# A change to a kernel

A Trainium2 kernel in Tile. Each change is traced through the code before it is run; then its result is given, and at the end why.

## The inputs

The reference program's inputs, by name, type and shape:

~~~text
x: float32 [2, 2048, 512]
ctx_1024: float32 [2, 77, 512]
mask_BxS2_ff1: float32 [2, 77]
g_xattn: float32 [2]
g_ffn: float32 [2]
L0_xattn_Wq: float32 [512, 512]
L0_xattn_bq: float32 [512]
L0_xattn_Wk: float32 [512, 512]
L0_xattn_bk: float32 [512]
L0_xattn_Wv: float32 [512, 512]
L0_xattn_bv: float32 [512]
L0_xattn_Wo: float32 [512, 512]
L0_xattn_bo: float32 [512]
L0_ffn_rhs: float32 [512, 512]
L1_xattn_Wq: float32 [1024, 512]
L1_xattn_Wk: float32 [1024, 512]
L1_xattn_Wv: float32 [1024, 512]
L1_xattn_Wo: float32 [512, 1024]
L1_xattn_bo: float32 [512]
L1_ffn_prototypes: float32 [32, 512]
L1_ffn_B: float32 [32, 16, 512]
L1_ffn_A: float32 [32, 512, 16]
L1_ffn_bias: float32 [32, 512]
L1_ffn_temp: float32 []
~~~

## The kernel

This version passes the check below. Parts that the changes do not touch are left out, as marked.

~~~python
import math
from contextlib import ExitStack
import numpy as np
import concourse.bacc as bacc
import concourse.bass as bass
import concourse.tile as tile
from concourse import bass_isa, bass_utils, mybir
from concourse._compat import with_exitstack
F16 = mybir.dt.float16
F32 = mybir.dt.float32
I32 = mybir.dt.int32
AF = mybir.ActivationFunctionType
ALU = mybir.AluOpType
AX = mybir.AxisListType
PSUM = bass.MemoryType.PSUM
DRAM = bass.MemoryType.DRAM
P = 128
D = 512
NB = 2
T = 2048
S = 77
H = 16
FL = H * S
NBLK = 10
FLP = NBLK * P
LO = FLP - P
MID = LO + FLP - FL
NT = NB * T // P
TPB = T // P
NE = 32
EPS = 1e-5
MAGIC = 12582912.0
LN15 = 15.0 * math.log(2.0)
BIG = 32768.0
G1 = [(0, 6), (6, 12), (12, 16)]
def blk_heads(b):
    lo = b * P
    hi = min(lo + P, FL) - 1
    return lo // S, hi // S + 1
def blk_rows(b):
    return min(P, FL - b * P)
class Unit:
    def __init__(self, base, begin=()):
        self.base, self.begin = base, tuple(begin)
class Life:
    def __init__(self, n, unit):
        self.n, self.unit, self.ops = n, unit, []
class Virt:
    def __init__(self, life, v, chain=()):
        self.life, self.v, self.chain = life, v, chain
    def real(self):
        x = self.life.unit.base
        for f, a, k in self.chain:
            x = getattr(x, f)(*a, **k)
        return x
    def _do(self, f, *a, **k):
        return Virt(self.life, getattr(self.v, f)(*a, **k), self.chain + ((f, a, k),))
    def __getitem__(self, i):
        return self._do("__getitem__", i)
    def rearrange(self, *a, **k):
        return self._do("rearrange", *a, **k)
    def unsqueeze(self, *a):
        return self._do("unsqueeze", *a)
    def broadcast_to(self, *a):
        return self._do("broadcast_to", *a)
    def bitcast(self, *a):
        return self._do("bitcast", *a)
    def __getattr__(self, n):
        return getattr(self.v, n)
def real(v):
    return v.real() if isinstance(v, Virt) else v
class Clock:
    HOP = 0.0
    hot = False
    slack, infl = 0.0, 1.0
    SAME = {"PE": 0.0, "DVE": 0.127, "ACT": 0.143, "POOL": 0.096, "DMA": 0.0}
    OTHER = {"PE": 0.2, "DVE": 0.15, "ACT": 0.15, "POOL": 0.09, "DMA": 0.0}
    def __init__(self):
        self.free = {e: [[0.0, 1e9]] for e in ("PE", "DVE", "ACT", "POOL", "PORT")}
        self.acc, self.end, self.prog, self.warm, self.floor, self.dmas = {}, 0.0, [], 3.4, 0.0, []
        self.ops, self.last, self.log = [], [], []
        self.all, self.units, self.needs = [], {}, {}
    def life(self, cls, unit):
        f = Life(len(self.all), unit)
        f.cls = cls
        self.all.append(f)
        return Virt(f, unit.base)
    def touched(self, ap):
        n, lo, hi, p0, p1 = self.span(ap)
        return [a[6] for q in self.acc.get(n, ()) for a in q if lo < a[1] and hi > a[0]]
    @staticmethod
    def span(ap):
        d = list(ap.ap)
        size = 2 if ap.dtype == F16 else 4
        off, p0, p1 = ap.offset, 0, 1
        if ap.space != DRAM:
            row, n = d.pop(0)
            p0, off = divmod(off, row)
            p1 = p0 + n
        return ap.tensor.name, off * size, (off + sum((n - 1) * s for s, n in d) + 1) * size, p0, p1
    def busy(self, t):
        return max([a[4] for q in self.acc.get(t.tensor.name, ()) for a in q], default=0.0)
    def when(self, ap):
        n, lo, hi, p0, p1 = self.span(ap)
        return max([a[4] for q in self.acc.get(n, ()) for a in q if lo < a[1] and hi > a[0]], default=0.0)
    def ready(self, me, rd, wr, deps=None, acc=None):
        t, acc = self.floor, self.acc if acc is None else acc
        for sp, w in [(s, False) for s in rd] + [(s, True) for s in wr]:
            n, slo, shi, sp0, sp1 = sp
            qs = acc.get(n, ())
            for q in qs if w else qs[:1]:
                for lo, hi, p0, p1, e, g, i in q:
                    if lo < shi and hi > slo and p0 < sp1 and p1 > sp0:
                        hop = self.SAME[g] if g == me else self.OTHER[g] + self.HOP
                        if e + hop > t:
# ... lines 116 to 119 left out
    def spans(self, me, reads, writes):
        rd, wr = [self.span(v) for v in reads], [self.span(v) for v in writes]
        return rd, [(wr[0][0], 0, 2048, 0, P)] if me == "PE" else wr
    @staticmethod
    def own(views, spans):
        return [(f"~{v.life.n}", *s[1:]) if isinstance(v, Virt) else s for v, s in zip(views, spans)]
    def probe(self, stages, reads, writes):
        eng, cost, port = stages[0]
        t = self.ready(eng, *self.spans(eng, reads, writes))
        return self.fit(self.free, eng, t, cost, port)[1] + cost
    def queue(self, t, issue, move):
        q = self.dmas
        i = len(q)
        while i and q[i - 1][0] >= t:
            i -= 1
        while True:
            h = max(t, q[i - 1][0] + q[i - 1][1] if i else 0.0)
            d = max(h + issue[1] + issue[2], q[i - 1][3] if i else 0.0)
            if i == len(q) or (h + issue[1] <= q[i][0] and d + move[1] <= q[i][2]):
                break
            i += 1
# ... lines 141 to 143 left out
    def seek(gaps, t, cost):
        i = len(gaps) - 1
        while i and gaps[i - 1][1] >= t + cost:
            i -= 1
        while max(gaps[i][0], t) + cost > gaps[i][1]:
            i += 1
        return i, max(gaps[i][0], t)
    def fit(self, free, me, t, cost, port):
        while True:
            i, f = self.seek(free[me], t, cost)
            if not port:
                return [(me, i)], f
            j, g = self.seek(free["PORT"], f, cost)
            if g <= f:
                return [(me, i), ("PORT", j)], f
            t = g
    @staticmethod
    def take(gaps, i, first, cost):
        s, e = gaps[i]
        gaps[i : i + 1] = [g for g in ([s, first], [first + cost, e]) if g[1] - g[0] > 0.03]
    def place(self, order, edges, back):
        n = len(self.ops)
        start, end, eng = [0.0] * n, [0.0] * n, [""] * n
        free, self.dmas, warm, sel = {e: [[0.0, 1e9]] for e in ("PE", "DVE", "ACT", "POOL", "PORT")}, [], 3.4, self.sel
        same, other = self.SAME, {e: v + self.HOP for e, v in self.OTHER.items()}
        for i in order:
            alts = self.ops[i][0]
            st = alts[0][0]
            pre = edges[i]
            if len(st) > 1:
                t = 0.0
                for j in pre:
                    g = eng[j]
                    e = end[j] + other[g] if not back else end[j] + other["DMA"]
                    if e > t:
                        t = e
                if back:
                    (a, ca, ga), (b, cb, gb) = st
                    start[i], end[i] = self.queue(t + gb, (b, cb, ga), (a, ca, 0.0))
                else:
                    start[i], end[i] = self.queue(t, *st)
                eng[i] = "DMA"
                continue
            best = None
            for k, (st, late, _) in enumerate(alts):
                me, cost, port = st[0]
                t = 0.0
                for j in pre:
                    g = eng[j]
                    e = end[j] + (same[me] if g == me else other[me] if back else other[g])
                    if e > t:
                        t = e
                gaps = free[me]
                if me == "PE" and not back:
                    if t > gaps[-1][0] + 2.0:
                        warm = t + 3.4
                    if max(gaps[-1][0], t) < warm and not self.hot:
                        cost *= 2
                q, f = self.fit(free, me, t, cost, port)
                v = f + cost + late * cost
                if best is None or v < best[0]:
                    best = (v, k, me, q, f, cost)
            _, sel[i], me, q, f, cost = best
            for g, k in q:
                self.take(free[g], k, f, cost)
            start[i], end[i], eng[i] = f, f + cost, me
        return start, end
    def chains(self, start, end):
        more, by = {}, {}
        for f in self.all:
            by.setdefault(id(f.unit), []).append((min(start[i] for i in f.ops), f.n, f))
        for us in self.units.values():
            for u in us:
                q = sorted(by.get(id(u), ()))
                if q:
                    for i in u.begin:
                        for j in q[0][2].first:
                            more.setdefault(j, set()).add(i)
                for (_, _, f), (_, _, g) in zip(q, q[1:]):
                    for i in f.final:
                        for j in g.first:
                            more.setdefault(j, set()).add(i)
        return more
    def share(self, start, end):
        for c, us in self.units.items():
            at = {id(u): max([end[i] for i in u.begin], default=0.0) for u in us}
            fs = sorted(((min(start[i] for i in f.ops), f.n, f) for f in self.all if f.cls == c))
            for t, _, f in fs:
                u = min(us, key=lambda u: at[id(u)])
                if at[id(u)] > t:
                    return False
                f.unit = u
                at[id(u)] = max(end[i] for i in f.ops)
        return True
    def refine(self, rounds):
        n = len(self.ops)
        self.sel = [0] * n
        base = [set(d) for _, d in self.ops]
        for f in self.all:
            mine = set(f.ops)
            f.first = [i for i in f.ops if not base[i] & mine]
            into = {j for i in f.ops for j in base[i]}
            f.final = [i for i in f.ops if i not in into]
        last = self.last
        start = [q[0] for q in self.prog]
        best = (1e9,)
        for r in range(rounds):
            old = [f.unit for f in self.all]
            if r and not self.share(start, last):
                for f, u in zip(self.all, old):
                    f.unit = u
            more = self.chains(start, last)
            pred = [list(d | more.get(i, set())) for i, d in enumerate(base)]
            succ = [[] for _ in range(n)]
            for i, d in enumerate(pred):
                for j in d:
                    succ[j].append(i)
            order = sorted(range(n), key=lambda i: (-last[i], -i))
            _, me = self.place(order, succ, True)
            order = sorted(range(n), key=lambda i: (-me[i], i))
            start, last = self.place(order, pred, False)
            best = min(best, (max(last), len(self.log), start, list(self.sel), [f.unit for f in self.all]))
            self.log.append(max(last))
        for f, u in zip(self.all, best[4]):
            f.unit = u
        return best[0], best[2], best[3]
    def add(self, fn, stages, reads, writes, order, alts=None):
        alts = [([(e, c * (1.0 if e == "PE" else self.infl), g) for e, c, g in s], late, f)
                for s, late, f in alts or [(stages, 0.0, fn)]]
        stages = alts[0][0]
        me = stages[-1][0]
# ... lines 275 to 278 left out
        self.ready(me, vr, vw, deps, self.needs)
        if len(stages) > 1:
            first, t = self.queue(t, *stages)
        else:
            eng, cost, port = stages[0]
            gaps = self.free[eng]
            if eng == "PE":
                s = gaps[-1][0]
                if t > s + 2.0:
                    self.warm = t + 3.4
                if max(s, t) < self.warm and not self.hot:
                    cost *= 2
            at, first = self.fit(self.free, eng, t, cost, port)
            for g, k in at:
                self.take(self.free[g], k, first, cost)
                if len(self.free[g]) > 80:
                    del self.free[g][0]
            t = first + cost
        i = len(self.prog)
        for f in {v.life for v in reads + writes if isinstance(v, Virt)}:
            f.ops.append(i)
        for acc, ss in ((self.acc, (rd, wr)), (self.needs, (vr, vw))):
            for sp, w in [(s, False) for s in ss[0]] + [(s, True) for s in ss[1]]:
                q = acc.setdefault(sp[0], ([], []))
                if w:
                    for k in range(2):
                        q[k][:] = [a for a in q[k] if not (sp[1] <= a[0] and a[1] <= sp[2] and sp[3] <= a[2] and a[3] <= sp[4])]
                q[0 if w else 1].append((*sp[1:], t, me, i))
        self.ops.append((alts, deps))
        self.last.append(t)
        self.end = max(self.end, t)
        self.prog.append((first, len(self.prog), fn, order, stages[0][:2]))
def _cols(ap):
    n = 1
    for s in ap.shape[1:]:
        n *= s
    return n
class Engine:
    def __init__(self, e, name, clock):
        self.e, self.name, self.clock = e, name, clock
    def __getattr__(self, op):
        f = getattr(self.e, op)
        def call(*a, **k):
            outs, ins = self.parts(a, k)
            self.clock.add(lambda: f(*map(real, a), **{n: real(v) for n, v in k.items()}), self.stages(op, outs, ins, ALU.pow in a), ins, outs, self.name)
        return call
    @staticmethod
    def parts(a, k):
        aps = [v for v in a if hasattr(v, "tensor")]
        kws = {n: v for n, v in k.items() if hasattr(v, "tensor")}
        outs = [kws.pop(n) for n in ("out", "accum_out") if n in kws]
        if "out" not in k and aps:
            outs.insert(0, aps.pop(0))
        return outs, aps + list(kws.values())
    def stages(self, op, outs, ins, power=False):
        o = outs[0]
        n = _cols(o)
        if "dma" in op:
            tr = "transpose" in op
            b = n * o.shape[0] * (2 if o.dtype == F16 else 4)
            run = min(list(v.ap)[-1][1] * (2 if v.dtype == F16 else 4) for v in (o, ins[0]))
            return [("HWDGE", 0.62 if tr else 0.45, 0.65),
                    ("DMA", 0.875e-3 * n if tr else b / (300e3 if run >= 512 else 150e3),
                     (1.4 if tr else 1.7) + self.clock.slack)]
        nm = self.name
        if nm == "PE":
            f32 = ins[0].dtype == F32
            return [(nm, max((4 if f32 else 1) * n * 0.4167e-3 + 0.0037, 1.75e-3 * _cols(ins[0]) if f32 else 0.027), 0.0)]
        ni = max([n] + [_cols(v) for v in ins])
        ptr = sum(1 for v in ins[1:] if _cols(v) == 1)
        ps = any(v.space == PSUM for v in ins)
        if nm == "ACT":
            return [(nm, 0.095 + ni * 0.833e-3 + 0.093 * (ptr + (len(outs) > 1)) - 0.045 * ps, 0.0)]
        inner = [v for v in ins if v.space != PSUM and _cols(v) > 1]
        if nm == "DVE":
            c, two = 1.04e-3, o.space != PSUM and not ps and n > 1
            fast = op in ("tensor_copy", "tensor_scalar")
            if fast and two:
                c = 0.52e-3
            if op == "memset":
                c = 0.52e-3 if o.dtype == F16 else 1.04e-3
            if op == "reciprocal":
                c = 6.25e-3
            port = (fast and two) or (op in ("tensor_tensor", "scalar_tensor_tensor") and len(inner) > 1)
            return [(nm, 0.08 + ni * c + 0.06 * ptr + 0.05 * ps, float(port))]
        if op == "partition_all_reduce":
            return [(nm, 0.6 + ni * 6.3e-3, 1.0)]
        bc = any(s == 0 for v in ins for s, _ in list(v.ap)[1:])
        c = (1.66e-3 if bc else 1.9e-3 if o.dtype == F16 else 2.08e-3) if op == "tensor_tensor" else (0.82e-3 if o.dtype == F16 else 0.86e-3) if op == "memset" else 0.9e-3
        b = 0.46 + 0.17 * n if power else 0.26
        return [(nm, b + ni * c, float(op != "memset"))]
def first_of(choices, *a):
    alts = []
    for e, op, late in choices:
        outs, ins = e.parts(a, {})
        st = e.stages(op, outs, ins)
        alts.append((st, late, lambda f=getattr(e.e, op): f(*map(real, a))))
    c = e.clock
    best = min(range(len(alts)), key=lambda i: c.probe(alts[i][0], ins, outs) + alts[i][1] * alts[i][0][0][1])
    st, late, fn = alts.pop(best)
    alts.insert(0, (st, late, fn))
    c.add(fn, st, ins, outs, choices[best][0].name, alts)
@with_exitstack
def flamingo(ctx: ExitStack, tc: tile.TileContext, I, out):
    nc = tc.nc
    opt = dict(first=(11, 10, 3, 4, 3),carve=('uuuu', 'utt'),bufs=(11, 11, 4, 5, 4, 2),pol=(9, 0, 0.2, 0, -0.5),pr=(10, 0, 5, 5, 0, 0, 0, 0),keep=5,bias=(1,0.6,1),win=-1,bonus=(0, 0, 0, -2),load='wk0 wv0 wk1_0 wq0 wk1_1 wo0 rhs wv1_1 wq1_1 wq1_0 wv1_0 wo1_0 wo1_1 At Bt',l1=1,res=(0, 1),ref=8,lat=(.05,.1,1),whole=(6,1,1,0,0))
    opt.update(I.get("_opt", {}))
    ck = Clock()
    ck.hot = opt.get("hot", False)
    ck.HOP, ck.slack, ck.infl = opt.get("lat", (0.18, 0.0, 1.0))
    V, SC, G, PE, SY = (Engine(e, n, ck) for e, n in (
        (nc.vector, "DVE"), (nc.scalar, "ACT"), (nc.gpsimd, "POOL"), (nc.tensor, "PE"), (nc.sync, "SP")))
    bias_ = opt.get("bias", (0.0, 0.0, 0.0))
    def tt(*a):
        first_of(((V, "tensor_tensor", bias_[0]), (G, "tensor_tensor", 0.0)), *a)
    def cpy(*a):
        first_of(((V, "tensor_copy", bias_[1]), (SC, "copy", 0.0)), *a)
    def zero(t):
        first_of(((V, "memset", bias_[2]), (G, "memset", 0.0)), t, 0.0)
    cp = ctx.enter_context(tc.tile_pool(name="cp", bufs=1))
    pp = ctx.enter_context(tc.tile_pool(name="pp", bufs=1))
    dr = ctx.enter_context(tc.tile_pool(name="dr", bufs=1, space=DRAM))
    psp = ctx.enter_context(tc.tile_pool(name="psp", bufs=1, space=PSUM))
    banks = [psp.tile([P, 512], F32, tag=f"bank{i}", name=f"bank{i}") for i in range(8)]
    dvb = banks.pop()
    banks = [Unit(b) for b in banks]
    ck.units["bank"] = list(banks)
    def ct(name, shape, dt=F32):
        return cp.tile(shape, dt, tag=name, name=name)
    def mm(but=None):
        t = min((b for b in banks if but is None or b is not but.life.unit), key=lambda b: ck.busy(b.base))
        banks.remove(t)
        banks.append(t)
        return ck.life("bank", t)
    slots, LIVES = {}, ("u", "E", "pp", "pt")
    gone = []
    def slot_pool(tag, shape, dt, n):
        slots[tag] = {"free": [], "shape": shape, "dt": dt, "left": n, "n": 0}
    def acq(tag, keep=0):
        r = slots[tag]
        while r["left"] + len(r["free"]) <= keep:
            yield False
        if r["left"]:
            r["left"] -= 1
            r["n"] += 1
            t = cp.tile(r["shape"], r["dt"], tag=f"{tag}_{r['n']}", name=f"{tag}_{r['n']}")
# ... lines 425 to 427 left out
        elif tag in LIVES:
            t = min(r["free"], key=lambda u: ck.when(u.base))
            r["free"].remove(t)
        else:
            t = min(r["free"], key=ck.when)
            r["free"] = [q for q in r["free"] if q is not t]
            return t
        return ck.life(tag, t)
    def add(tag, t, begin=()):
        n_ = len(ck.prog)
        if tag == "pp":
            V.memset(t[:, FL:], 0.0)
        u = Unit(t, list(begin) + list(range(n_, len(ck.prog))))
        ck.units.setdefault(tag, []).append(u)
        return u
    def rel(tag, t):
        slots[tag]["free"].append(t.life.unit if tag in LIVES else t)
    def carve(t, tags):
        flat = t.rearrange("p a n -> p (a n)")
        o = 0
        for g in tags:
            g = {"u": "u", "E": "E", "p": "pp", "t": "pt"}[g]
            n = {"u": D, "E": FL, "pp": FLP // 2, "pt": FLP // 2}[g]
            v = flat[:, o : o + n]
            o += n
            begin = ck.touched(v)
            if g == "pp":
                v = f16v(v)
            elif g == "pt":
                v = f16v(v).rearrange("p (a n) -> p a n", n=P)
            slots[g]["free"].append(add(g, v, begin))
    def until(*names):
        while not all(sw.get(n) for n in names):
            yield False
    def f16v(t):
        return t.bitcast(F16)
    nx, nu, ne, npp, npt, nw = opt.get("bufs", (10, 17, 4, 4, 6, 4))
    n1 = opt.get("first", (10, 8, 4, 2, 2))
    for tag, shape, dt, n in (("x", [P, D], F32, n1[0]), ("u", [P, D], F32, n1[1]), ("E", [P, FL], F32, n1[2]),
                              ("pp", [P, FLP], F16, n1[3]), ("pt", [P, NBLK, P], F16, n1[4]),
                              ("W", [P, 4, D], F32, nw)):
        slot_pool(tag, shape, dt, n)
    def split(h, l, src, scale):
        SC.activation(h, src, AF.Copy, scale=scale)
        V.scalar_tensor_tensor(l, src, scale, h, ALU.mult, ALU.subtract)
    sw = {"l1": 0}
    done = {"x": 0, "L0": 0, "L1": 0}
    mhalf = ct("mhalf", [P, 2])
    V.memset(mhalf, -0.5)
    phalf = ct("phalf", [P, 2])
    V.memset(phalf, 0.5)
    magic = ct("magic", [P, 1])
    V.memset(magic, MAGIC)
    unmagic = ct("unmagic", [P, 1])
    V.memset(unmagic, -MAGIC)
    mx = ct("mx", [P, 18 + P])
    cb = ct("cb", [8, P])
    V.memset(mx, 0.0)
    ipad = pp.tile([P, 320], F16, tag="ipad", name="ipad")
    V.memset(ipad, 0.0)
    G.affine_select(out=ipad[:, 96:224], in_=ipad[:, 96:224], compare_op=ALU.not_equal, fill=1.0,
                    base=0, pattern=[[-1, P]], channel_multiplier=1)
    eye = pp.tile([P, P], F32, tag="eye", name="eye")
    V.tensor_copy(eye, ipad[:, 96:224])
    ctxT = pp.tile([P, 4, NB, S], F32, tag="ctxT", name="ctxT")
    SY.dma_start(out=ctxT, in_=I["ctxT"].rearrange("(k p) b s -> p k b s", p=P))
    cols = ct("cols", [P, 16])
    SY.dma_start(out=cols, in_=I["cols"])
    bq, bk, bv, bo1 = (cols[:, i : i + 4] for i in range(0, 16, 4))
    row = pp.tile([P, D + NB * S + 5], F32, tag="row", name="row")
    mk = row[:, D : D + NB * S].rearrange("p (b s) -> p b s", b=NB)
    gv = row[:, D + NB * S : D + NB * S + 4]
    tmpb = row[:, D + NB * S + 4 :]
    def absmax(c0, src):
        n = len(src.shape) - 1
        V.tensor_reduce(mx[: src.shape[0], c0 : c0 + 1], src, (AX.X, AX.XY, AX.XYZ)[n - 1],
                        ALU.max, apply_absolute_value=True)
    def norm2(c0, src, junk=None):
        n = _cols(src)
        j = None
        if junk is None:
            j = yield from acq("E")
            junk = f16v(j)
        jv = junk[: src.shape[0], :n]
        if len(src.shape) == 3:
            jv = jv.rearrange("p (a b) -> p a b", a=src.shape[1])
        c = mx[: src.shape[0], c0 : c0 + 1]
        SC.activation(jv, src, AF.Square, accum_out=c)
        G.tensor_tensor(c, c, phalf[: src.shape[0], :1], ALU.pow)
        if j is not None:
            rel("E", j)
        yield True
    def gmax(name, c0, c1):
        k = c1 - c0
        am = ct(name, [P, k])
        ps = mm()
        PE.transpose(ps[:, :P], mx[:, c0 : c0 + P], eye)
        V.tensor_reduce(cb[:k, :1], ps[:k, :P], AX.X, ALU.max)
        V.tensor_copy(cb[:k, 1:], cb[:k, :1].broadcast_to([k, P - 1]))
        ps = mm()
        PE.transpose(ps[:, :k], cb[:k, :], eye[:k, :k])
        V.tensor_scalar(am, ps[:, :k], 1e-15, None, ALU.max)
        return am
    def pow2_of(name, am):
        k = am.shape[-1]
        e = ct(name + "_e", [P, k])
        V.tensor_scalar(e.bitcast(I32), am.bitcast(I32), 0x7F800000, None, ALU.bitwise_and)
        s = ct(name + "_s", [P, k])
        V.reciprocal(s, e)
        V.tensor_scalar(s, s, 8192.0, None, ALU.mult)
        return s
    def bound(name, am, add=None):
        t = ct(name, [P, 1])
        V.tensor_tensor(t, am[:, 1:2], am[:, 2:3], ALU.max)
        V.tensor_scalar(t, t, am[:, 0:1], 64.0, ALU.mult, ALU.mult)
        if add is not None:
            V.tensor_tensor(t, t, add, ALU.add)
        V.tensor_scalar(t, t, 1e-15, None, ALU.max)
        return pow2_of(name + "2", t)
    W = {}
    A = ct("A", [P, 4, 2, FL], F16)
    U = ct("U", [P, NBLK, 2, D], F16)
    BB = ct("BB", [P, 4, 2, D], F16)
    AA = ct("AA", [P, 4, 2, D], F16)
    Bh, Bl, Ah, Al = BB[:, :, 0], BB[:, :, 1], AA[:, :, 0], AA[:, :, 1]
    def w32(t):
        return t.bitcast(F32).rearrange("p (k n) -> p k n", k=4)
    uf = U.rearrange("p k a n -> p (k a n)")
    for n, ts in (("Wb", [BB.rearrange("p k a n -> p (k a n)")]), ("Wa", [AA.rearrange("p k a n -> p (k a n)")]),
                  ("Wu", [uf[:, i * 4096 : (i + 1) * 4096] for i in range(2)])):
        slots[n] = {"free": [w32(t) for t in ts], "left": 0}
    wtag = {}
    def loader():
        src = {"wk0": I["wk0T"], "wq0": I["wq0T"], "wv0": I["wv0T"], "wo0": I["wo0T"], "rhs": I["rhs"],
               "wk1_0": I["wk1T"][:, :512], "wk1_1": I["wk1T"][:, 512:],
               "wq1_0": I["wq1"][:512, :], "wq1_1": I["wq1"][512:, :],
               "wv1_0": I["wv1T"][:, :512], "wv1_1": I["wv1T"][:, 512:],
               "wo1_0": I["wo1T"][:512, :], "wo1_1": I["wo1T"][512:, :],
               "Bt": I["Bt"], "At": I["At"]}
        names = opt.get("load", "wk0 wq0 wv0 wo0 rhs wk1_0 wk1_1 wq1_0 wq1_1 wv1_0 wv1_1 wo1_0 wo1_1 Bt At").split()
        for i, n in enumerate(names):
            if all(q in ("wo1_0", "wo1_1", "Bt", "At") for q in names[i:]):
                sw["late"] = True
            tags = {"Bt": ("Wb",), "At": ("Wa",), "wo1_0": ("W",), "wo1_1": ("W",),
                    **opt.get("wtags", {"wq1_0": ("Wu", "W"), "wq1_1": ("Wu", "W")})}.get(n, ("Wb", "Wa", "W", "Wu"))
            def at(k):
                q = slots[k]
                return 0.0 if q["left"] else min([ck.when(t) for t in q["free"]], default=1e9)
            while min(map(at, tags)) == 1e9:
                yield False
            k = min(tags, key=at)
            t = yield from acq(k)
            wtag[n] = k
            if i == 2:
                sw["rowd"] = True
                SY.dma_start(out=row, in_=I["row"].unsqueeze(0).broadcast_to([P, D + NB * S + 5]))
            SY.dma_start(out=t, in_=src[n].rearrange("(k p) n -> p k n", p=P))
            W[n] = t
            ck.end = 0.0
            yield True
        sw["loaded"] = True
    def early_over():
        while not sw.get("late") or len(slots["Wu"]["free"]) < 2:
            yield False
    def wget(n):
        while n not in W:
            yield False
        return W[n]
    def wrel(n):
        rel(wtag[n], W.pop(n))
    def proj(wt, evac):
        for m2 in range(2):
            ps = mm()
            for m in range(2):
                mo = 2 * m2 + m
                o = ps[:, m * NB * S : (m + 1) * NB * S]
                for k in range(4):
                    PE.matmul(o, wt[:, k, mo * P : (mo + 1) * P], ctxT[:, k].rearrange("p b s -> p (b s)"),
                              start=(k == 0), stop=(k == 3))
            evac(m2, ps)
            yield True
    def evac_bias(dst, bias):
        def f(m2, ps):
            for m in range(2):
                mo = 2 * m2 + m
                SC.activation(dst[:, mo, :], ps[:, m * NB * S : (m + 1) * NB * S], AF.Identity,
                              bias=bias[:, mo : mo + 1])
        return f
    kst = ct("kst", [P, H, S], F16)
    v0 = ct("v0", [P, 2, NBLK, 96], F16)
    wq0h = ct("wq0h", [P, 4, D], F16)
    wq0l = ct("wq0l", [P, 4, D], F16)
    wo0h = ct("wo0h", [P, 4, D], F16)
    wo0l = ct("wo0l", [P, 4, D], F16)
    c0 = ct("c0", [P, 1])
    c1 = ct("c1", [P, 1])
    kf = pp.tile([P, 4, NB * S], F32, tag="kf", name="kf")
    vf = pp.tile([P, 4, NB * S], F32, tag="vf", name="vf")
    kst1_d = dr.tile([P, H, S], F16, tag="kst_d", name="kst_d")
    kb_d = dr.tile([2, H, S], F16, tag="kb_d", name="kb_d")
    v01_d = dr.tile([P, 2 * NBLK * 96], F16, tag="v0_d", name="v0_d")
    A1_d = dr.tile([P, 8, FL], F16, tag="A_d", name="A_d")
    U1_d = dr.tile([4, 2, P, FLP], F16, tag="U_d", name="U_d")
    S_ = {}
# ... lines 632 to 637 left out
    def build_k(b, dst):
# ... lines 639 to 642 left out
        cpy(m, mk[96:, b, :].unsqueeze(1).broadcast_to([32, H, S]))
        for i, a in enumerate((0, 1, 0)):
            for j in range(4):
                d = dst[32 * i : 32 * i + 32].rearrange("p (g j) s -> p g j s", j=4)
# ... lines 647 to 650 left out
        bl = f16v(t)[:4, 8 * S + FL : 16 * S + FL].rearrange("p (a g s) -> p a g s", a=2, g=4)
        for g2, ps in enumerate(ps2):
            for g in range(2):
                PE.matmul(ps[:4, g * S : (g + 1) * S], bsel[:, 2 * g2 + g, :], kf[:, 2 * g2 + g, b * S : (b + 1) * S],
                          start=True, stop=True)
            gs = slice(2 * g2, 2 * g2 + 2)
# ... lines 657 to 666 left out
    def prepK():
        w = yield from wget("wk0")
        yield from proj(w, evac_bias(kf, bk))
        wrel("wk0")
        absmax(0, kf)
        yield True
        S_["K"] = pow2_of("sK", gmax("amK", 0, 1))
        yield from until("row")
        V.tensor_scalar(sKb, anyv, S_["K"], None, ALU.mult)
        sw["kf"] = True
        yield from build_k(0, kst)
        sw["k"] = True
# ... lines 679 to 697 left out
    def prepQ():
        w = yield from wget("wq0")
        yield from norm2(1, w, wq0h.rearrange("p k n -> p (k n)"))
        absmax(17, bq)
# ... lines 702 to 706 left out
        V.tensor_scalar(c0, c0, 2.0 ** 32, None, ALU.mult)
        V.tensor_tensor(sWq, sWq, c0, ALU.min)
        V.tensor_tensor(c0, sWq, S_["K"], ALU.mult)
        V.tensor_scalar(sBb, anyv, c0, 1.0 / (512.0 * BIG), ALU.mult, ALU.mult)
# ... lines 711 to 714 left out
        yield True
        wrel("wq0")
        sw["q"] = True
    def build_v(b, v0):
        for hl in range(2):
# ... lines 720 to 728 left out
                    V.scalar_tensor_tensor(vbd[r, :, c], src, S_["V"][r, :], vbd[r, :, c],
                                           ALU.mult, ALU.subtract)
            yield True
            for half in range(2):
                ps = mm()
                for q in range(5):
                    k = half * 5 + q
                    h0, h1 = blk_heads(k)
                    o = ps[:, q * 96 : q * 96 + 96]
                    gs = sorted({h // 4 for h in range(h0, h1)})
                    for i, g in enumerate(gs):
                        w0 = 128 + 128 * k - 308 * g
                        st = 96 - 32 * (4 * g - h0)
                        PE.matmul(o, vbd[:, g, w0 : w0 + 128], ipad[:, st : st + 96],
                                  start=(i == 0), stop=(i == len(gs) - 1))
                cpy(v0[:, hl, half * 5 : half * 5 + 5, :],
                        ps[:, :480].rearrange("p (q n) -> p q n", n=96))
# ... lines 746 to 768 left out
    def prep0b():
        yield from build_k(1, kst1_d)
        vs = yield from acq("E")
        v01 = f16v(vs)[:, : 2 * NBLK * 96].rearrange("p (a k n) -> p a k n", a=2, k=NBLK)
        yield from build_v(1, v01)
        SY.dma_start(out=v01_d, in_=f16v(vs)[:, : 2 * NBLK * 96])
        rel("E", vs)
        sw["0b"] = True
        yield True
# ... lines 778 to 812 left out
    def compact(name):
        return pp.tile([P, NB, 8, S], F32, tag=name, name=name)
    def evac_heads(kc, i):
        def f(m2, ps):
            mo = 4 * i + 2 * m2
            cpy(kc[:, :, mo : mo + 2, :], ps[:, : 4 * S].rearrange("p (m b s) -> p b m s", m=2, b=2))
        return f
    def fold(wof, kc, b, prs, ms):
        a = mm()
        ps2 = a, mm(a)
        o = 0
        for m in ms:
            for pr in prs:
                for r in range(2):
                    rs = slice(64 * r, 64 * r + 64)
                    PE.matmul(ps2[r][:, o : o + S], wof(pr)[rs, m * P : (m + 1) * P], kc[rs, b, pr, :],
                              start=True, stop=True)
                o += S
        return [ps[:, :o] for ps in ps2]
    def head2(t, pr0, n, r):
        return t[:, 2 * pr0 * S : 2 * (pr0 + n) * S].rearrange("p (m r s) -> p m r s", m=n, r=2)[:, :, r, :]
# ... lines 834 to 912 left out
        for src, kc, sc, bias in ((I["wq1"], S_["k1"], S_["A"], None), (I["wo1T"], S_["v1"], S_["U"], bo1)):
# ... lines 914 to 957 left out
    def prepM():
# ... lines 959 to 965 left out
        ones = pp.tile([P, P], F32, tag="ones", name="ones")
# ... lines 967 to 1019 left out
    def sml(c, lo, hi):
        n = x_t[c].tensor.name
        if n not in small:
            small[n] = cp.tile([P, 128], F32, tag=f"s_{n}", name=f"s_{n}")
        return small[n][:, lo:hi]
    where_ = {}
    def pst(c, lo, hi):
        n = x_t[c].tensor.name
        i = where_.setdefault(n, len(where_))
        assert i < 12
        return dvb[:, 17 * i + lo : 17 * i + hi]
# ... lines 1031 to 1033 left out
        st = sml(c, 0, 6)
# ... lines 1035 to 1082 left out
    def softmax(E3, o, h0, h1, raw, nm, su, scale, shift):
        o3 = o.rearrange("p (h s) -> p h s", s=S)
        V.tensor_reduce(raw[:, h0:h1], o3, AX.X, ALU.max, negate=True)
        V.tensor_scalar(nm[:, h0:h1], raw[:, h0:h1], scale, shift, ALU.mult, ALU.add)
        for h in range(h0, h1):
            SC.activation(E3[:, h, :], o3[:, h - h0, :], AF.Exp, bias=nm[:, h : h + 1],
                          scale=scale, accum_out=su[:, h : h + 1])
    def mm12(ps, xv, wh, wl, stop=True):
        n = 0
        for x0, w_ in ((0, wh), (0, wl), (4, wh)):
            for k in range(4):
                PE.matmul(ps, xv[:, x0 + k, :], w_(k), start=(n == 0), stop=stop and n == 11)
                n += 1
    def L0(c):
# ... lines 1097 to 1132 left out
        E = yield from acq("E", 0 if sw.get("U") else opt.get("res", (0, 0))[0])
# ... lines 1134 to 1176 left out
        V.tensor_reduce(am, xn, AX.X, ALU.max, apply_absolute_value=True)
# ... lines 1178 to 1181 left out
        SC.activation(xn, xn, AF.Identity, bias=magic, scale=iv)
# ... lines 1183 to 1185 left out
        SC.activation(h, xn, AF.Identity, bias=unmagic)
# ... lines 1187 to 1202 left out
    def L1(c):
# ... lines 1204 to 1220 left out
        E = yield from acq("E", 0 if sw.get("U") else opt.get("res", (0, 0))[0])
# ... lines 1222 to 1239 left out
        held = banks.pop()
# ... lines 1241 to 1253 left out
    def M1(c):
# ... lines 1255 to 1269 left out
        V.scalar_tensor_tensor(n0, o, c5, np2, ALU.mult, ALU.add)
        V.tensor_scalar(nd, n0, xq, 0.0, ALU.subtract, ALU.min)
        m8 = sml(c, 16, 24)
        V.max(m8, nd)
# ... lines 1274 to 1294 left out
        ps = mm()
        mm12(ps, xv, lambda k: Bh[:, k, :], lambda k: Bl[:, k, :])
        rel("u", xT)
        SC.activation(wt[:, 0:NE], w, AF.Copy, scale=2.0 ** 14)
# ... lines 1299 to 1306 left out
        ps = mm()
        mm12(ps, hv, lambda k: Ah[:, k, :], lambda k: Al[:, k, :], stop=False)
        PE.matmul(ps, wT[:96, :], bst, start=False, stop=True)
        rel("u", hT)
        wts.append((wt, top, wT, pw))
        V.scalar_tensor_tensor(xt, ps, c6, xt, ALU.mult, ALU.add)
        b, r = divmod(c, TPB)
# ... lines 1314 to 1316 left out
    def chain(c):
        while done["x"] != c:
            yield False
        xt = yield from acq("x")
        done["x"] += 1
        b, r = divmod(c, TPB)
        SY.dma_start(out=xt, in_=I["x"][b, r * P : (r + 1) * P, :])
        x_t[c] = xt
        yield True
        for i, f in enumerate((L0, F0, L1, M1)):
            ph[c] = i
            yield from f(c)
    def grow(dst):
        for i, t_ in enumerate(("x", "u", "E", "pp", "pt")):
            slots[t_]["left"] += dst[i] - size[i]
            size[i] = dst[i]
    def more():
        yield from until("loaded")
        cv = opt.get("carve", ("uuuu", "uuuu", "ppt", "ttt"))
        for i in range(nw):
            t = yield from acq("W")
            carve(t, cv[i])
        yield from until("M", "A", "U")
        carve(S_["k1"][:, 0], opt.get("c1", "u"))
        carve(S_["v1"][:, 0], opt.get("c2", "u"))
        grow(opt.get("mid", size))
        yield from until("1b")
        carve(S_["k1"][:, 1], opt.get("c1", "u"))
        carve(S_["v1"][:, 1], opt.get("c2", "u"))
        gone.extend((ipad, eye, ctxT, row, kf, vf))
        grow((nx, nu, ne, npp, npt))
    def second():
        yield from until("M")
        yield from prep0b()
        yield from prep1b()
    size = list(n1)
    def where(g):
        o = []
        while g is not None:
            o.append(f"{g.__name__}:{g.gi_frame.f_lineno}")
            g = g.gi_yieldfrom
        return o
    nch = opt.get("nch") or NT
    stg, late, age, urge, end = opt.get("pol", (9.0, 0.0, 0.5, 0.0, 0.0))
    pr = opt.get("pr", (0,) * 9)
    jobs = [[0.0, -urge - u_, g, 0] for u_, g in zip((0,) + tuple(pr), (
        loader(), prepK(), prepQ(), prepB(), prepV(), prepR(), prepA(), prepU(), prepM()))]
    jobs += [[0.0, -99.0, more(), 0], [0.0, late, second(), 0]]
    jobs += [[stg * c, c, chain(c), 0] for c in range(nch)]
    bonus = opt.get("bonus", (0.0, 0.0, 0.0, 0.0))
    blocked, now, marks, fin = [], 0.0, {}, {}
    steps, win = {}, opt.get("win", 1.0)
    def step(j):
        return (j[2].__name__, j[3])
    def est(j):
        t = j[0] + (j[1] if j[2].__name__ != "chain" else 0.0)
        eng, cost = steps.get(step(j), ("", 0.0))
        for s, e in ck.free.get(eng, ()):
            if max(s, t) + cost <= e:
                return max(s, t)
        return t
    def key(j):
        if j[2].__name__ != "chain":
            return j[0] + j[1]
        return j[0] - bonus[ph.get(j[1], 0)] + (age if len(jobs) + len(blocked) > nx else end) * j[1]
    tab = opt.get("tab")
    span_ = {}
    def ident(j):
        return (j[2].__name__, j[1] if j[2].__name__ == "chain" else 0, j[3])
    def pick():
        if tab:
            return min((tab.get(ident(j), j[0]), i) for i, j in enumerate(jobs))[1]
        if win < 0:
            return min((key(j), i) for i, j in enumerate(jobs))[1]
        es = [(est(j), j) for j in jobs]
        t0 = min(e for e, _ in es)
        def prio(e, j):
            if j[2].__name__ != "chain":
                return (-1000.0, e)
            a_ = age if len(jobs) + len(blocked) > nx else end
            return (a_ * j[1] - bonus[ph.get(j[1], 0)], e)
        return min(((prio(e, j), i) for i, (e, j) in enumerate(es) if e <= t0 + win))[1]
    while jobs or blocked:
        if not jobs:
            print({t: (q["left"], len(q["free"])) for t, q in slots.items()}, [(b[1], where(b[2])) for b in blocked])
        assert jobs, "no job can go on"
        j = jobs[pick()]
        if j[0] > opt.get("stop", 1e9):
            print("work", sum(q[4][1] for q in ck.prog if q[4][0] == "PE" and q[0] < opt["stop"] - 50.0))
            raise SystemExit
        n_ = len(ck.prog)
        ck.end = 0.0
        ck.floor = 0.0 if tab else j[0] if j[2].__name__ == "second" or (j[2].__name__ == "chain" and j[1] not in x_t) else 0.0
        try:
            ok = next(j[2])
        except StopIteration:
            ok = None
        if ok is False:
            jobs.remove(j)
            blocked.append(j)
            continue
        now = max(now, j[0])
        for n in sw:
            marks.setdefault(n, now)
        if ok is None and j[2].__name__ == "chain":
            fin[j[1]] = now
        if ok is None:
            jobs.remove(j)
        else:
            if len(ck.prog) > n_:
                steps.setdefault(step(j), ck.prog[n_][4])
                span_[ident(j)] = (n_, len(ck.prog))
            j[0] = max(j[0], ck.end)
            j[3] += 1
        for b in blocked:
            b[0] = max(b[0], now)
        jobs += blocked
        blocked = []
    if opt.get("vt"):
        print("marks", {n: round(t, 1) for n, t in marks.items()}, {c: round(t) for c, t in fin.items()})
        print("virtual", {n: round(q[-1][0], 1) for n, q in ck.free.items()})
        if opt["vt"] == 2:
            raise SystemExit
    if opt.get("man", 1):
        ctx.enter_context(tc.manual_schedule())
    prog = [(p[0], i, p[2]) for i, p in enumerate(ck.prog)]
    if opt.get("ref"):
        end_, st, sel = ck.refine(opt["ref"])
        ck.rst = st
        prog = [(st[i], i, ck.ops[i][0][sel[i]][2]) for i in range(len(st))]
        if opt.get("get") is not None:
            opt["get"]["end"] = end_
            opt["get"]["st"] = st
            opt["get"]["tab"] = {k: min(st[a:b]) for k, (a, b) in span_.items()}
            opt["get"]["span"] = span_
        if opt.get("vt") == 3:
            raise SystemExit
    for t, _, fn in sorted(prog, key=lambda q: q[:2]):
        r = fn()
        if opt.get("log") is not None:
            opt["log"][r.ins.name] = t
def build(shapes, nch=None, opt=None):
    nc = bacc.Bacc("TRN2", target_bir_lowering=False, num_devices=1)
    I = {n: nc.dram_tensor(n + "_dram", list(s), F32, kind="ExternalInput").ap() for n, s in shapes.items()}
    I["_opt"] = dict(opt or {}, nch=nch)
    out = nc.dram_tensor("out_0_dram", [NB, T, D], F32, kind="ExternalOutput").ap()
    with tile.TileContext(nc, auto_bufs=True, schedule_with_timeline_sim=True) as tc:
        flamingo(tc, I, out)
    nc.finalize()
    return nc
def lay(a):
    f = {k: np.asarray(v) for k, v in a.items()}
    c = np.ascontiguousarray
    return {
        "x": f["x"],
        "cols": c(np.concatenate([f[n].reshape(4, P).T for n in (
            "L0_xattn_bq", "L0_xattn_bk", "L0_xattn_bv", "L1_xattn_bo")], 1)),
        "row": np.concatenate([f["L0_xattn_bo"], f["mask_BxS2_ff1"].reshape(-1), f["g_xattn"], f["g_ffn"],
                               f["L1_ffn_temp"].reshape(1)]),
        "ctxT": c(f["ctx_1024"].transpose(2, 0, 1)),
        "wq0T": c(f["L0_xattn_Wq"].T),
        "wk0T": c(f["L0_xattn_Wk"].T),
        "wv0T": c(f["L0_xattn_Wv"].T),
        "wo0T": c(f["L0_xattn_Wo"].T),
        "rhs": f["L0_ffn_rhs"],
        "wq1": f["L1_xattn_Wq"],
        "wk1T": c(f["L1_xattn_Wk"].T),
        "wv1T": c(f["L1_xattn_Wv"].T),
        "wo1T": c(f["L1_xattn_Wo"].T),
        "protoT": c(f["L1_ffn_prototypes"].T),
        "Bt": c(f["L1_ffn_B"].transpose(2, 0, 1).reshape(D, D)),
        "At": c(f["L1_ffn_A"].transpose(0, 2, 1).reshape(D, D)),
        "mbias": f["L1_ffn_bias"],
    }
def kernel(**inputs):
    a = lay(inputs)
    nc = build({k: v.shape for k, v in a.items()})
    r = bass_utils.run_bass_kernel_spmd(nc, [{k + "_dram": v for k, v in a.items()}], core_ids=[0])
    return r.results[0]["out_0_dram"]
~~~

## The check

Each version is built for the chip and then run in the instruction-level simulator with its race detector on. The run must end, and the outputs must be finite and agree with the reference within bounds. A version can fail by a data race, a semaphore race, a deadlock, NaN or inf, wrong values, a read of memory that it has not written, or a refusal by the build. The simulator fills memory that was never written with NaN and refuses most reads of bytes that still belong to an earlier tile. Tile gives a tile its slot at its first write; tiles of one tag take their slots in the order in which the code first writes them, while other ready work may be reordered; a deadlock over slots is found when the kernel is built. The race detector takes semaphore waits and drains, with what follows from them, as order. Queue order serves between TensorE's matmuls and transposes, except in the row-tile case below; on another engine it does not order a compute instruction's write after an earlier compute instruction's read, whatever the distance. It also counts as data races, when nothing orders them, two engines on one PSUM bank and 32-partition quadrant, reads included; two matmuls from different row tiles of one tiling mode into one bank and quadrant; and two Pool instructions in which different Q7 cores both read or both write the same 16 partitions, the cores being counted from each operand's start partition. A wait on an engine's compute instruction covers its earlier compute instructions. Most reads of SBUF or PSUM bytes last written under another tensor's name are refused, padding included.

## Change 1, to the kernel above

~~~diff
--- before.py
+++ after.py
@@ -208,6 +208,29 @@
                 self.take(free[g], k, f, cost)
             start[i], end[i], eng[i] = f, f + cost, me
         return start, end
+    BEAT = 0.2165
+    def lulls(self, st, upto, head):
+        sel = [self.ops[i][0][self.sel[i]][0] for i in range(len(st))]
+        pe = sorted((st[i], st[i] + g[0][1]) for i, g in enumerate(sel) if g[0][0] == "PE")
+        held = {}
+        for f in self.all:
+            if f.cls == "bank":
+                held.setdefault(id(f.unit), []).append((min(st[i] for i in f.ops), max(st[i] + sel[i][0][1] for i in f.ops)))
+        e = 1.5
+        for n, (s, t) in enumerate(pe):
+            if e > upto:
+                break
+            gap = s - e + (head if n == 0 else 0.0)
+            if gap > 0.25:
+                best = None
+                for u in self.units["bank"]:
+                    q = held.get(id(u), ())
+                    if not any(a < s and b + 0.3 > e for a, b in q):
+                        since = max([b for _, b in q if b <= e], default=0.0)
+                        best = min(best or (since, u), (since, u), key=lambda v: v[0])
+                if best:
+                    yield e, max(1, int((gap - 0.05) / self.BEAT)), best[1].base
+            e = max(e, t)
     def chains(self, start, end):
         more, by = {}, {}
         for f in self.all:
@@ -381,10 +404,10 @@
 @with_exitstack
 def flamingo(ctx: ExitStack, tc: tile.TileContext, I, out):
     nc = tc.nc
-    opt = dict(first=(11, 10, 3, 4, 3),carve=('uuuu', 'utt'),bufs=(11, 11, 4, 5, 4, 2),pol=(9, 0, 0.2, 0, -0.5),pr=(10, 0, 5, 5, 0, 0, 0, 0),keep=5,bias=(1,0.6,1),win=-1,bonus=(0, 0, 0, -2),load='wk0 wv0 wk1_0 wq0 wk1_1 wo0 rhs wv1_1 wq1_1 wq1_0 wv1_0 wo1_0 wo1_1 At Bt',l1=1,res=(0, 1),ref=8,lat=(.05,.1,1),whole=(6,1,1,0,0))
+    opt = dict(first=(11, 10, 3, 4, 3),carve=('uuuu', 'utt'),bufs=(11, 11, 4, 5, 4, 2),pol=(9, 0, 0.2, 0, -0.5),pr=(10, 0, 5, 5, 0, 0, 0, 0),keep=5,bias=(1,0.6,1),win=-1,bonus=(0, 0, 0, -2),load='wk0 wv0 wk1_0 wq0 wk1_1 wo0 rhs wv1_1 wq1_1 wq1_0 wv1_0 wo1_0 wo1_1 At Bt',l1=1,res=(0, 1),ref=8,heat=270.0,lat=(.05,.1,1),whole=(6,1,1,0,0))
     opt.update(I.get("_opt", {}))
     ck = Clock()
-    ck.hot = opt.get("hot", False)
+    ck.hot = opt.get("heat", 0.0) > 0.0
     ck.HOP, ck.slack, ck.infl = opt.get("lat", (0.18, 0.0, 1.0))
     V, SC, G, PE, SY = (Engine(e, n, ck) for e, n in (
         (nc.vector, "DVE"), (nc.scalar, "ACT"), (nc.gpsimd, "POOL"), (nc.tensor, "PE"), (nc.sync, "SP")))
@@ -487,6 +510,7 @@
     V.memset(ipad, 0.0)
     G.affine_select(out=ipad[:, 96:224], in_=ipad[:, 96:224], compare_op=ALU.not_equal, fill=1.0,
                     base=0, pattern=[[-1, P]], channel_multiplier=1)
+    heat = pp.tile([P, 512], F16, tag="heat", name="heat")
     eye = pp.tile([P, P], F32, tag="eye", name="eye")
     V.tensor_copy(eye, ipad[:, 96:224])
     ctxT = pp.tile([P, 4, NB, S], F32, tag="ctxT", name="ctxT")
@@ -569,7 +593,7 @@
             if all(q in ("wo1_0", "wo1_1", "Bt", "At") for q in names[i:]):
                 sw["late"] = True
             tags = {"Bt": ("Wb",), "At": ("Wa",), "wo1_0": ("W",), "wo1_1": ("W",),
-                    **opt.get("wtags", {"wq1_0": ("Wu", "W"), "wq1_1": ("Wu", "W")})}.get(n, ("Wb", "Wa", "W", "Wu"))
+                    "wq1_0": ("Wu", "W"), "wq1_1": ("Wu", "W")}.get(n, ("Wb", "Wa", "W", "Wu"))
             def at(k):
                 q = slots[k]
                 return 0.0 if q["left"] else min([ck.when(t) for t in q["free"]], default=1e9)
@@ -1442,7 +1466,7 @@
     prog = [(p[0], i, p[2]) for i, p in enumerate(ck.prog)]
     if opt.get("ref"):
         end_, st, sel = ck.refine(opt["ref"])
-        ck.rst = st
+        ck.sel = sel
         prog = [(st[i], i, ck.ops[i][0][sel[i]][2]) for i in range(len(st))]
         if opt.get("get") is not None:
             opt["get"]["end"] = end_
@@ -1451,6 +1475,11 @@
             opt["get"]["span"] = span_
         if opt.get("vt") == 3:
             raise SystemExit
+        if ck.hot:
+            prog.append((-1.0, -1, lambda: nc.vector.memset(heat, 1.0)))
+        for t, k, b in ck.lulls(st, opt.get("heat", 0.0), opt.get("head", 3.0)):
+            for j in range(k):
+                prog.append((t, -1, lambda b=b: nc.tensor.matmul(b, heat[:, :P], heat, start=True, stop=True)))
     for t, _, fn in sorted(prog, key=lambda q: q[:2]):
         r = fn()
         if opt.get("log") is not None:
~~~

### Trace

1. The hunks in order.
 - `Clock` gains `BEAT` and the generator `lulls`, which reads `self.ops`, `self.sel`, the `Life` list and `self.units["bank"]` (seven PSUM units).
 - `opt` gains `heat=270.0`, and `ck.hot` is now true.
 - A new tile `heat`, [128, 512] F16, own tag, pool `pp`: 1024 bytes per partition.
 - The loader's `opt.get("wtags", ...)` becomes its literal default.
 - `ck.rst = st` becomes `ck.sel = sel`.
 - At emission, a DVE memset of `heat` is added at time -1.0, and groups of k matmuls are added at each lull's time, writing a whole bank.

2. Who writes `heat` before it is read? `prog.append((-1.0, -1, lambda: nc.vector.memset(heat, 1.0)))`. The list is sorted by `q[:2]`, and all modelled starts are at least 0, so the memset is traced first. It fills all 512 columns on 128 partitions. Every matmul comes later, and Tile derives the cross-engine wait from the access history, because the tile is passed by name. The virtual clock does not know `heat`, but the clock only chooses an order and does not issue waits. No other line writes `heat`, so one wait covers all later reads.

3. Operand legality: `nc.tensor.matmul(b, heat[:, :P], heat, start=True, stop=True)`. The stationary operand is [128, 128] F16, the moving one [128, 512] F16, and the output a [128, 512] F32 bank tile. That is 2 KiB per partition, exactly one bank; the Trainium skill's page on PSUM allows up to 512 fp32 columns for one matmul. Each value is 128 × 1 × 1 = 128, finite. Both F16 operands agree in dtype. Whole tiles are passed without `[:]` in existing calls such as `V.memset(mhalf, -0.5)`, which reach the engine unchanged.

4. Is the bank really idle in program order? `lulls` takes each PE op (s, t) in start order with e the latest PE end so far, and accepts a unit only if no life has `a < s and b + 0.3 > e`. For each life on an accepted unit, either a >= s or b <= e - 0.3. With e = 100.0 and s = 101.0, a life of 95.0 to 99.5 is accepted: all its starts precede 100.0, so all its ops, the evacuating read included, are traced before the dummy. A life of 95.0 to 99.8 is rejected. A life starting at 101.0 is traced after a dummy timed 100.0. No life is open across the dummies, so `start=True`, which clears the bank's written bits, cuts no accumulation group.

5. Ties: a real op with st equal to e sorts after the dummies, since their index is -1. Could it belong to an accepted unit's older life? Its end would be at least e, and `b + 0.3 > e` would reject that unit. Its own life cannot be a later one either, as a >= s > e. The k dummies of a gap share a key, and Python's sort is stable and never compares lambdas.

6. First trip: n = 0, e = 1.5, `gap = s - e + 3.0`. Can s be below 1.5, so that the dummies at 1.5 fall inside the first life? That life has a = s, so `a < s` is false and it would not be rejected. The visible early PE work is `proj`, which needs `ctxT` and the weights. A load costs at least 0.45 + 0.65 issue and 1.7 + 0.1 completion in `stages`, nearly 3 µs before movement. s is therefore well above 1.5 for it. With s = 9.0, gap = 10.5 and k = int(10.45 / 0.2165) = 48 matmuls at 1.5. Some preparations are left out, and an early PE op there is not judged. A middle trip with gap 0.5 gives k = 2. The loop breaks when e passes 270, and a real op delayed by dummies keeps its traced order.

7. Does `held` use the final assignment? `refine` ends with `f.unit = u` from `best[4]`, and st and sel come from the same best tuple. `ck.sel = sel` is needed, since `self.sel` otherwise holds the last round's choices rather than the best round's. `f.ops` collects every op with a `Virt` of that life among reads or writes, and a life with no ops would already fail in `chains`. `held = banks.pop()` in `L1` only steers `mm`; use of that bank still appears as a life. `dvb` is popped before the units are made, so dummies never touch it.

8. PSUM order against other engines: a dummy overwrites a bank that ACT or DVE read earlier. The bank is the same Tile tile, so the write-after-read produces a semaphore wait, and same-bank accesses of two engines are serialised. The 0.3 margin is only for speed. A following reader of the bank waits on its own life's matmul, later on PE.

9. Neighbours on PE: the dummy is followed in its bank by the next life's first matmul with no read between. Does queue order serve? For full-height matmuls, yes. `fold` writes `ps2[r]` from rows `rs = slice(64 * r, 64 * r + 64)`, so r = 1 uses the lower row tile after a full-array dummy. The counted race is between different row tiles of one tiling mode. The dummy is the whole 128-row array, another mode, overlapping both halves; the Trainium skill's PSUM page likewise names row tiles of one mode, and its tensor engine page says matmuls start and complete in program order. `fold` puts r = 0 and r = 1 in separate banks with `mm(a)` in the first assignment, and when `share` reassigns the units it gives overlapping lives different ones. The suspicion closes on the mode.

10. Stale values: would a later life read 128s? The printed lives read what they wrote: `proj` fills `o` with `start=(k == 0)`, `mm12` starts on n == 0, and `gmax` reads `ps[:k, :P]` and `ps[:, :k]`. A life depending on old bank content would have depended on an arbitrary earlier life.

11. Deadlock: each dummy waits only for instructions traced earlier (memset, readers of closed lives), so it cannot create a cycle. `ck.hot` removes the doubling of PE cost in `add` and `place`, which reorders jobs; slot acquisition and the dependency sets still govern, and `share` refuses overlapping lives.

12. Space: 1024 bytes are added. Printed tiles at the late peak: slot pools 104192, A, U, BB, AA 56576, kst and v0 6304, wq0/wo0 splits 16384, compact 9856, small 5632, mx and cb 1096, ones 512; total 200552. With `heat`, 201576 against about 212,800. If `ipad`, `eye`, `ctxT`, `row`, `kf`, `vf` (11228) are still held before growth, the total is 200552 - 12096 + 11228 + 1024 = 200708. Tiles in left-out lines and the use of `gone` also count, so the exact total cannot be formed. `heat` is written first, so it need not split the later freed area.

13. `wtags`: `opt` never sets that key, so the literal equals the old default. `ck.rst` has no printed reader.

14. Weighing: no certain fault was found. The riskiest access is the whole-bank write of the dummy with `start=True`, closed by `if not any(a < s and b + 0.3 > e for a, b in q)` with the emission sort and Tile's bank dependencies. What remains is unseen space and the new order under `hot`. The forecast is a pass.

Verdict before the run: it passes the check (chance of passing: 85 in 100).

### Result

The version passed the check. It also gave the right result on a Trainium2 chip.

## Why change 1 passed

A near version read memory that it had not written, or went out of bounds:

~~~text
RuntimeError: Attempt to read data for sbuf tensor heat_81 (id: 13) accessed memory that's uninitialized
~~~

From that version to this one:

~~~diff
--- before.py
+++ after.py
@@ -512,5 +512,4 @@
                     base=0, pattern=[[-1, P]], channel_multiplier=1)
     heat = pp.tile([P, 512], F16, tag="heat", name="heat")
-    V.memset(heat, 1.0)
     eye = pp.tile([P, P], F32, tag="eye", name="eye")
     V.tensor_copy(eye, ipad[:, 96:224])
@@ -1468,5 +1467,5 @@
     if opt.get("ref"):
         end_, st, sel = ck.refine(opt["ref"])
-        ck.rst = st
+        ck.sel = sel
         prog = [(st[i], i, ck.ops[i][0][sel[i]][2]) for i in range(len(st))]
         if opt.get("get") is not None:
@@ -1477,7 +1476,9 @@
         if opt.get("vt") == 3:
             raise SystemExit
+        if ck.hot:
+            prog.append((-1.0, -1, lambda: nc.vector.memset(heat, 1.0)))
         for t, k, b in ck.lulls(st, opt.get("heat", 0.0), opt.get("head", 3.0)):
             for j in range(k):
-                prog.append((t + j * ck.BEAT, -1, lambda b=b: nc.tensor.matmul(b, heat[:, :P], heat, start=True, stop=True)))
+                prog.append((t, -1, lambda b=b: nc.tensor.matmul(b, heat[:, :P], heat, start=True, stop=True)))
     for t, _, fn in sorted(prog, key=lambda q: q[:2]):
         r = fn()
~~~

The place most easily broken is the first read of `heat` by the dummy matmuls. They are appended after `refine`, so the model never learns that they read `heat`. What keeps it right is `prog.append((-1.0, -1, lambda: nc.vector.memset(heat, 1.0)))`. `prog` is sorted by `q[:2]` and no modelled start is below 0, so the memset is traced before every matmul. Tile then makes the wait.

The near version used `V.memset(heat, 1.0)`. The wrapper `V` sends that call through `ck.add`, so the memset was emitted at the start that `refine` gave it. With no reader in the model it had no urgency. The first dummies come at `e = 1.5`. The message names `heat_81` as uninitialized; only the dummies read `heat` and only that memset writes it, so a matmul was emitted ahead of the memset. Code order decides; the message confirms the buffer.

The same diff replaces `t + j * ck.BEAT` by `t`. The first gap is lengthened by `head`, 3.0, so the old times could run past `s`, into a bank's next life with `start=True`. That harm is not run. Now all dummies of a gap carry its start `e`, and the test `a < s and b + 0.3 > e` covers that point for s above 1.5.

The trace in hindsight. Step 2 decided it: the memset at -1.0 sorts first and no modelled start is below 0. Steps 4 and 5 close the bank risk through the test on `held` and the index -1.

Recounted: 10.45 / 0.2165 gives 48, 0.45 / 0.2165 gives 2, and the sums 200552, 201576 and 200708 of the listed tiles hold. The list in step 12 leaves out some small printed tiles, such as `cols` with 64 bytes, which does not change its conclusion.

Step 6 left preparation code that is not printed unjudged, step 10 argued in general about unprinted lives, and step 12 could not form the full total. The pass settles these for this build: the space fits and no output is spoiled beyond the bounds. The result on the chip shows the outputs right there too.

To carry over. When instructions are added outside a kernel's own scheduling model, check that the write of every buffer they read is emitted before them, since the model cannot see those reads and may place the write late.
